# A change to a kernel

A Trainium2 kernel in raw Bass. Each change is traced through the code before it is run; then its result is given, and at the end why.

## The inputs

From the reference program:

~~~python
kernel_name = 'mk_cond_resid_d2_seqx_r4_4a8c89'
_drawn_inputs = setup_inputs
def setup_inputs(seed: int=0):
    np.random.seed(seed)
    _w = jnp.asarray
    def _rec_inputs():
        import jax
        import jax.numpy as jnp
        _rk = jax.random.key(seed)
        x = -7.109e-05 + 0.9999 * jax.random.normal(jax.random.fold_in(_rk, 1), (128, 64, 512), jnp.float32)
        _lenS = 64 - jax.random.randint(jax.random.fold_in(_rk, 7), (128,), 0, max(1, 64 // 4) + 1, jnp.int32)
        _lenS2 = 64 - jax.random.randint(jax.random.fold_in(_rk, 8), (128,), 0, max(1, 64 // 4) + 1, jnp.int32)
        itok_B_0_7 = jax.random.randint(jax.random.fold_in(_rk, 11), (128,), 0, 8, jnp.int32)
        itok_B_1_198 = jax.random.randint(jax.random.fold_in(_rk, 12), (128,), 1, 199, jnp.int32)
        return (x, itok_B_0_7, itok_B_1_198)
    x, itok_B_0_7, itok_B_1_198 = _rec_inputs()
    def _L0_cond_setup():
        import jax, jax.numpy as jnp
        import numpy as np
        B, C, D, T, N_SUBJECTS = (128, 64, 64, 512, 8)
        key = jax.random.key(seed)
        kx, ks, kw = jax.random.split(key, 3)
        x = jax.random.normal(kx, (B, C, T), dtype=jnp.float32)
        subjects = jax.random.randint(ks, (B,), 0, N_SUBJECTS, dtype=jnp.int64)
        weights = jax.random.normal(kw, (N_SUBJECTS, C, D), dtype=jnp.float32) * (1.0 / C ** 0.5)
        return {'x': x, 'subjects': subjects, 'weights': weights}
    _L0_cond_all = _L0_cond_setup()
    _L0_cond_in = {k: v for k, v in _L0_cond_all.items() if k in ('weights',)}
    del _L0_cond_all
    def _L1_cond_setup():
        import jax, jax.numpy as jnp
        import numpy as np
        B, C, T = (128, 64, 512)
        S, D = (200, 64)
        key = jax.random.key(seed)
        k1, k2, k3 = jax.random.split(key, 3)
        x = jax.random.normal(k1, (B, C, T), dtype=jnp.float32)
        conditions = jax.random.randint(k2, (B,), 0, S, dtype=jnp.int64)
        weights = jax.random.normal(k3, (S, C, D), dtype=jnp.float32) / jnp.sqrt(jnp.float32(C))
        return {'x': x, 'conditions': conditions, 'weights': weights}
    _L1_cond_all = _L1_cond_setup()
    _L1_cond_in = {k: v for k, v in _L1_cond_all.items() if k in ('weights',)}
    del _L1_cond_all
    return {'x': x, 'itok_B_0_7': itok_B_0_7, 'itok_B_1_198': itok_B_1_198, 'L0_cond_weights': _L0_cond_in['weights'], 'L1_cond_weights': _L1_cond_in['weights']}
def setup_inputs(seed=0):
    import zlib
    import numpy as np
    out = dict(_drawn_inputs(seed))
    spreads = {}
    factors = {}
    for name, (base, spread) in spreads.items():
        noise = np.random.default_rng([zlib.crc32(name.encode()), seed]).standard_normal(out[name].shape)
        drawn = base * np.exp(spread * noise) if base else spread * noise
        out[name] = jnp.asarray(drawn.astype(out[name].dtype))
    for name, factor in factors.items():
        out[name] = (out[name] * factor).astype(out[name].dtype)
    return out
~~~

## The kernel

This version passes the check below.

~~~python
import concourse.bass as bass
from concourse import mybir
from contextlib import ExitStack
def kernel_body(
    nc: bass.Bass,
    x_dram: bass.AP,
    subject_dram: bass.AP,
    cond_dram: bass.AP,
    w0_dram: bass.AP,
    w1_dram: bass.AP,
    out_dram: bass.AP,
):
    fp32 = mybir.dt.float32
    i32 = mybir.dt.int32
    ALU = mybir.AluOpType
    B, C, T = x_dram.shape
    S0 = w0_dram.shape[0]
    P = 2 * C
    J = 2
    Q = C // J
    SLOT = 4
    SLOTS = B // SLOT
    UNIT = 2 * SLOT
    UNITS = B // UNIT
    BANK = 512
    assert B == P and T == BANK and UNIT * C == BANK
    ROWS = S0 * C // P
    BLOCKS = [(0, 1), (1, 3), (4, 4), (8, 4), (12, 4)]
    M_COLUMNS = 4
    M_RING = 8
    M_BANK = 6
    Y_RING = 3
    TURN = 8
    TURNS = C // TURN
    W1_RING = 4
    POOL = mybir.EngineType.Pool
    HALVES = [slice(0, C), slice(C, P)]
    QUARTERS = [slice(r * Q, (r + 1) * Q) for r in range(SLOT)]
    x_view = x_dram.rearrange("(s b) (p j) t -> (b p) s (j t)", b=SLOT, j=J)
    out_view = out_dram.rearrange("(p h) c t -> (h c) p t", h=2)
    ctx = ExitStack()
    with ctx:
        def sb(name, shape, dt):
            return ctx.enter_context(nc.sbuf_tensor(name, shape, dt))
        def sem(name):
            return ctx.enter_context(nc.semaphore(name))
        xy = sb("xy", [P, SLOTS, J * T], fp32)
        w0_rows = sb("w0_rows", [P, ROWS, C], fp32)
        w0t = sb("w0t", [P, S0 * C], fp32)
        w1_rows = sb("w1_rows", [B, C, C], fp32)
        w1 = sb("w1", [P, UNITS * SLOT, C], fp32)
        w0b = sb("w0b", [P, UNITS * SLOT, C], fp32)
        m = sb("m", [P, 2, M_RING, J, C], fp32)
        ident = sb("ident", [P, P], fp32)
        cond = sb("cond", [B, 1], i32)
        subjects = sb("subjects", [1, B], i32)
        psum = ctx.enter_context(nc.psum_tensor("psum", [P, 8, BANK], fp32))
        w0_psum = psum[0:C, 7, :]
        s_cond = sem("s_cond")
        s_subjects = sem("s_subjects")
        s_w0_rows = sem("s_w0_rows")
        s_gather = sem("s_gather")
        s_zeros = sem("s_zeros")
        s_ident = sem("s_ident")
        s_w0_turned = sem("s_w0_turned")
        s_w0t = sem("s_w0t")
        s_w1_plus = sem("s_w1_plus")
        s_w1_turned = sem("s_w1_turned")
        s_w1_v = sem("s_w1_v")
        s_w1_s = sem("s_w1_s")
        s_w0b = sem("s_w0b")
        s_m_psum = sem("s_m_psum")
        s_m_v = sem("s_m_v")
        s_m_s = sem("s_m_s")
        s_y_psum = sem("s_y_psum")
        s_y_v = sem("s_y_v")
        s_y_s = sem("s_y_s")
        s_x = [sem(f"s_x{n}") for n in range(UNITS)]
        s_out = [sem(f"s_out{n}") for n in range(UNITS)]
        block = ctx.enter_context(nc.Block())
        @block.sync
        def _(sp):
            for v in range(UNITS):
                sp.dma_start(xy[:, 2 * v:2 * v + 2, :], x_view[:, 2 * v:2 * v + 2, :]).then_inc(s_x[v], 16)
            for v in range(UNITS):
                sp.wait_ge(s_y_v, SLOT * (v + 1))
                sp.wait_ge(s_y_s, SLOT * (v + 1))
                sp.dma_start(out_view[:, SLOT * v:SLOT * (v + 1), :],
                             xy[:, 2 * v:2 * v + 2, :].rearrange("q s (h t) -> q (s h) t", h=2)
                             ).then_inc(s_out[v], 16)
            for v in range(UNITS):
                sp.wait_ge(s_out[v], 16)
        @block.gpsimd
        def _(pool):
            nc.gpsimd.memset(ident[:, :], 0.0).then_inc(s_zeros, 1)
            pool.wait_ge(s_zeros, 1)
            nc.gpsimd.affine_select(out=ident[:, :], in_=ident[:, :], compare_op=ALU.not_equal, fill=1.0,
                                    base=0, pattern=[[-1, P]], channel_multiplier=1).then_inc(s_ident, 1)
            pool.wait_ge(s_cond, 16)
            nc.gpsimd.indirect_dma_start(
                out=w1_rows[:, :, :].rearrange("b d e -> b (d e)"), out_offset=None,
                in_=w1_dram.rearrange("s d e -> s (d e)"),
                in_offset=bass.IndirectOffsetOnAxis(ap=cond[:, 0:1], axis=0)).then_inc(s_gather, 16)
            pool.wait_ge(s_subjects, 16)
            for first in range(0, B, 2 * UNIT):
                _, picked = nc.values_load_multi_w_load_instructions(
                    subjects[0:1, first:first + 2 * UNIT], engines=(POOL,), min_val=0, max_val=S0 - 1,
                    skip_runtime_bounds_check_because="subjects index the 8 matrices")
                if first == 0:
                    pool.wait_ge(s_gather, 16)
                    pool.wait_ge(s_w0t, 4)
                for n in range(2 * UNIT):
                    v, odd, r = (first + n) // UNIT, n // SLOT % 2, n % SLOT
                    nc.gpsimd.tensor_copy(w0b[HALVES[odd], v * SLOT + r, :],
                                          w0t[HALVES[odd], bass.ds(picked[n] * C, C)]).then_inc(s_w0b, 1)
        @block.tensor
        def _(pe):
            pe.wait_ge(s_ident, 1)
            pe.wait_ge(s_w0_rows, 16)
            for z in range(ROWS):
                last = nc.tensor.transpose(w0_psum[:, z * P:(z + 1) * P], w0_rows[:, z, :], ident[:, :])
            last.then_inc(s_w0_turned, 1)
            of = ident[:, :].rearrange("q (v o r) -> q o v r", o=2, r=SLOT)
            pe.wait_ge(s_w1_plus, 1)
            for n in range(TURNS):
                if n >= W1_RING:
                    before = n - W1_RING
                    pe.wait_ge((s_w1_v, s_w1_s)[before % 2], before // 2 + 1)
                for z in range(TURN):
                    for odd, rows in enumerate(HALVES):
                        last = nc.tensor.matmul(psum[rows, n % W1_RING, z * C:(z + 1) * C],
                                                w1_rows[:, :, n * TURN + z], of[:, odd, :, :],
                                                start=True, stop=True)
                last.then_inc(s_w1_turned, 1)
            def products(k):
                first, n = BLOCKS[k]
                pe.wait_ge(s_w0b, UNIT * (first + n))
                if k >= 1:
                    pe.wait_ge(s_m_v, k)
                    pe.wait_ge(s_m_s, k)
                for v in range(first, first + n):
                    for j in range(J):
                        for r in range(SLOT):
                            for odd, rows in enumerate(HALVES):
                                at = (v % M_COLUMNS * J + j) * C
                                last = nc.tensor.matmul(psum[QUARTERS[r], M_BANK + odd, at:at + C],
                                                        w0b[rows, v * SLOT + r, j * Q:(j + 1) * Q],
                                                        w1[rows, v * SLOT + r, :], start=True, stop=True)
                last.then_inc(s_m_psum, 1)
            def apply(k):
                first, n = BLOCKS[k]
                pe.wait_ge(s_m_v, k + 1)
                pe.wait_ge(s_m_s, k + 1)
                for v in range(first, first + n):
                    pe.wait_ge(s_x[v], 16)
                    for a in range(2):
                        step = 2 * v + a
                        if step >= Y_RING:
                            pe.wait_ge(s_y_v, 2 * (step - Y_RING + 1))
                            pe.wait_ge(s_y_s, 2 * (step - Y_RING + 1))
                        for j in range(J):
                            for h in range(2):
                                r = 2 * a + h
                                for odd, columns in enumerate(HALVES):
                                    last = nc.tensor.matmul(psum[columns, 2 * (step % Y_RING) + h, :],
                                                            m[QUARTERS[r], odd, v % M_RING, j, :],
                                                            xy[QUARTERS[r], 2 * v + odd, j * T:(j + 1) * T],
                                                            start=j == 0, stop=j == J - 1)
                        last.then_inc(s_y_psum, 1)
            pe.wait_ge(s_w1_v, TURNS // 2)
            pe.wait_ge(s_w1_s, TURNS // 2)
            products(0)
            for k in range(len(BLOCKS)):
                if k + 1 < len(BLOCKS):
                    products(k + 1)
                apply(k)
        def copy_w1(eng, copy, done, n):
            eng.wait_ge(s_w1_turned, n + 1)
            copy(w1[:, :, n * TURN:(n + 1) * TURN],
                 psum[:, n % W1_RING, :].rearrange("q (k p) -> q p k", k=TURN)).then_inc(done, 1)
        def copy_m(eng, copy, done, odd, k):
            first, n = BLOCKS[k]
            eng.wait_ge(s_m_psum, k + 1)
            if first + n > M_RING:
                eng.wait_ge(s_y_psum, 2 * (first + n - M_RING))
            at = first % M_COLUMNS * J * C
            copy(m[:, odd, first % M_RING:first % M_RING + n, :, :].rearrange("q v j e -> q (v j e)"),
                 psum[:, M_BANK + odd, at:at + n * J * C]).then_inc(done, 1)
        def copy_y(eng, copy, done, odd, step):
            v, a = step // 2, step % 2
            eng.wait_ge(s_y_psum, step + 1)
            if a == 0:
                eng.wait_ge(s_y_psum, step + 2)
            for h in range(2):
                copy(xy[HALVES[h], 2 * v + odd, a * T:(a + 1) * T],
                     psum[HALVES[odd], 2 * (step % Y_RING) + h, :]).then_inc(done, 1)
        def copies(eng, copy, w1_done, m_done, y_done, odd):
            for n in range(odd, TURNS, 2):
                copy_w1(eng, copy, w1_done, n)
            copy_m(eng, copy, m_done, odd, 0)
            copy_m(eng, copy, m_done, odd, 1)
            for k, (first, n) in enumerate(BLOCKS):
                for step in range(2 * first, 2 * (first + n)):
                    copy_y(eng, copy, y_done, odd, step)
                if k + 2 < len(BLOCKS):
                    copy_m(eng, copy, m_done, odd, k + 2)
        @block.vector
        def _(dve):
            dve.wait_ge(s_ident, 1)
            dve.wait_ge(s_w0_turned, 1)
            turned = w0_psum.rearrange("q (y j s k) -> q j s k y", y=J, j=J, s=S0)
            one = ident[0:C, 0:C].rearrange("q (o k y j) -> q j o k y", o=1, y=J, j=J)
            for rows in HALVES:
                for j in range(J):
                    nc.vector.tensor_tensor(
                        w0t[rows, :].rearrange("q (s j k y) -> q j s k y", s=S0, j=J, y=J)[:, j, :, :, :],
                        turned[:, j, :, :, :],
                        one[:, j, :, :, :].to_broadcast((C, S0, Q // J, J)), ALU.add).then_inc(s_w0t, 1)
            dve.wait_ge(s_gather, 16)
            diagonal = w1_rows[:, :, :].rearrange("b d e -> b (d e)")[:, ::C + 1]
            nc.vector.tensor_scalar_add(diagonal, diagonal, 1.0).then_inc(s_w1_plus, 1)
            copies(dve, nc.vector.tensor_copy, s_w1_v, s_m_v, s_y_v, 0)
        @block.scalar
        def _(act):
            act.dma_start(cond[:, :], cond_dram.rearrange("(b o) -> b o", o=1)).then_inc(s_cond, 16)
            act.dma_start(w0_rows[:, :, :], w0_dram.rearrange("s (k j) d -> (s k) j d", j=ROWS)
                          ).then_inc(s_w0_rows, 16)
            act.dma_start(subjects[:, :], subject_dram.rearrange("(o b) -> o b", o=1)).then_inc(s_subjects, 16)
            copies(act, nc.scalar.copy, s_w1_s, s_m_s, s_y_s, 1)
_INS = ['x', 'itok_B_0_7', 'itok_B_1_198', 'L0_cond_weights', 'L1_cond_weights']
_OUTS = [((128, 64, 512), 'float32')]
def kernel(**inputs):
    import numpy as _np
    import concourse.bacc as _bacc
    from concourse import mybir as _mybir
    from concourse.bass_utils import run_bass_kernel_spmd as _run
    nc = _bacc.Bacc("TRN2", target_bir_lowering=False, num_devices=1)
    arrays, args = {}, []
    for name in _INS:
        a = _np.ascontiguousarray(inputs[name])
        arrays[f"in_{name}_dram"] = a
        args.append(nc.dram_tensor(f"in_{name}_dram", a.shape, _mybir.dt.from_np(a.dtype), kind="ExternalInput").ap())
    for i, (shape, dtype) in enumerate(_OUTS):
        dt = _mybir.dt.from_np(_np.dtype(dtype))
        args.append(nc.dram_tensor(f"out_{i}_dram", shape, dt, kind="ExternalOutput").ap())
    kernel_body(nc, *args)
    r = _run(nc, [arrays], core_ids=[0])
    got = tuple(r.results[0][f"out_{i}_dram"] for i in range(len(_OUTS)))
    return got[0]
~~~

## The check

Each version is built for the chip and then run in the instruction-level simulator with its race detector on. The run must end, and the outputs must be finite and agree with the reference within bounds. A version can fail by a data race, a semaphore race, a deadlock, NaN or inf, wrong values, a read of memory that it has not written, or a refusal by the build. The simulator fills memory that was never written with NaN and refuses most reads of bytes that still belong to an earlier tile.

## Change 1, to the kernel above

~~~diff
--- before.py
+++ after.py
@@ -32,7 +32,7 @@
     Y_RING = 3
     TURN = 8
     TURNS = C // TURN
-    W1_RING = 4
+    W1_RING = 3
     POOL = mybir.EngineType.Pool
     HALVES = [slice(0, C), slice(C, P)]
     QUARTERS = [slice(r * Q, (r + 1) * Q) for r in range(SLOT)]
@@ -60,6 +60,7 @@
         s_subjects = sem("s_subjects")
         s_w0_rows = sem("s_w0_rows")
         s_gather = sem("s_gather")
+        s_gather_sent = sem("s_gather_sent")
         s_zeros = sem("s_zeros")
         s_ident = sem("s_ident")
         s_w0_turned = sem("s_w0_turned")
@@ -77,16 +78,27 @@
         s_y_s = sem("s_y_s")
         s_x = [sem(f"s_x{n}") for n in range(UNITS)]
         s_out = [sem(f"s_out{n}") for n in range(UNITS)]
+        def y_place(v):
+            if v == 0:
+                return w1_rows[:, 0:2 * J * T // C, :].rearrange("q (s a) e -> q s (a e)", s=2)
+            return xy[:, 2 * v - 2:2 * v, :]
         block = ctx.enter_context(nc.Block())
         @block.sync
         def _(sp):
-            for v in range(UNITS):
-                sp.dma_start(xy[:, 2 * v:2 * v + 2, :], x_view[:, 2 * v:2 * v + 2, :]).then_inc(s_x[v], 16)
+            def load(s, n):
+                sp.dma_start(xy[:, s:s + n, :], x_view[:, s:s + n, :]).then_inc(s_x[s // 2], 16)
+            sp.dma_start(cond[:, :], cond_dram.rearrange("(b o) -> b o", o=1)).then_inc(s_cond, 16)
+            load(0, 2)
+            load(2, 1)
+            sp.wait_ge(s_gather_sent, 1)
+            load(3, 1)
+            for v in range(2, UNITS):
+                load(2 * v, 2)
             for v in range(UNITS):
                 sp.wait_ge(s_y_v, SLOT * (v + 1))
                 sp.wait_ge(s_y_s, SLOT * (v + 1))
                 sp.dma_start(out_view[:, SLOT * v:SLOT * (v + 1), :],
-                             xy[:, 2 * v:2 * v + 2, :].rearrange("q s (h t) -> q (s h) t", h=2)
+                             y_place(v).rearrange("q s (h t) -> q (s h) t", h=2)
                              ).then_inc(s_out[v], 16)
             for v in range(UNITS):
                 sp.wait_ge(s_out[v], 16)
@@ -100,7 +112,8 @@
             nc.gpsimd.indirect_dma_start(
                 out=w1_rows[:, :, :].rearrange("b d e -> b (d e)"), out_offset=None,
                 in_=w1_dram.rearrange("s d e -> s (d e)"),
-                in_offset=bass.IndirectOffsetOnAxis(ap=cond[:, 0:1], axis=0)).then_inc(s_gather, 16)
+                in_offset=bass.IndirectOffsetOnAxis(ap=cond[:, 0:1], axis=0),
+                engine_sem=s_gather_sent).then_inc(s_gather, 16)
             pool.wait_ge(s_subjects, 16)
             for first in range(0, B, 2 * UNIT):
                 _, picked = nc.values_load_multi_w_load_instructions(
@@ -120,17 +133,15 @@
             for z in range(ROWS):
                 last = nc.tensor.transpose(w0_psum[:, z * P:(z + 1) * P], w0_rows[:, z, :], ident[:, :])
             last.then_inc(s_w0_turned, 1)
-            of = ident[:, :].rearrange("q (v o r) -> q o v r", o=2, r=SLOT)
             pe.wait_ge(s_w1_plus, 1)
             for n in range(TURNS):
                 if n >= W1_RING:
-                    before = n - W1_RING
-                    pe.wait_ge((s_w1_v, s_w1_s)[before % 2], before // 2 + 1)
+                    pe.wait_ge(s_w1_v, n - W1_RING + 1)
+                    pe.wait_ge(s_w1_s, n - W1_RING + 1)
                 for z in range(TURN):
-                    for odd, rows in enumerate(HALVES):
-                        last = nc.tensor.matmul(psum[rows, n % W1_RING, z * C:(z + 1) * C],
-                                                w1_rows[:, :, n * TURN + z], of[:, odd, :, :],
-                                                start=True, stop=True)
+                    bank = 2 * (n % W1_RING) + z // 4
+                    last = nc.tensor.transpose(psum[0:C, bank, (z % 4) * B:(z % 4 + 1) * B],
+                                               w1_rows[:, :, n * TURN + z], ident[:, :])
                 last.then_inc(s_w1_turned, 1)
             def products(k):
                 first, n = BLOCKS[k]
@@ -152,7 +163,7 @@
                 pe.wait_ge(s_m_v, k + 1)
                 pe.wait_ge(s_m_s, k + 1)
                 for v in range(first, first + n):
-                    pe.wait_ge(s_x[v], 16)
+                    pe.wait_ge(s_x[v], 32 if v == 1 else 16)
                     for a in range(2):
                         step = 2 * v + a
                         if step >= Y_RING:
@@ -167,17 +178,19 @@
                                                             xy[QUARTERS[r], 2 * v + odd, j * T:(j + 1) * T],
                                                             start=j == 0, stop=j == J - 1)
                         last.then_inc(s_y_psum, 1)
-            pe.wait_ge(s_w1_v, TURNS // 2)
-            pe.wait_ge(s_w1_s, TURNS // 2)
+            pe.wait_ge(s_w1_v, TURNS)
+            pe.wait_ge(s_w1_s, TURNS)
             products(0)
             for k in range(len(BLOCKS)):
                 if k + 1 < len(BLOCKS):
                     products(k + 1)
                 apply(k)
-        def copy_w1(eng, copy, done, n):
+        def copy_w1(eng, copy, done, odd, n):
             eng.wait_ge(s_w1_turned, n + 1)
-            copy(w1[:, :, n * TURN:(n + 1) * TURN],
-                 psum[:, n % W1_RING, :].rearrange("q (k p) -> q p k", k=TURN)).then_inc(done, 1)
+            bank = 2 * (n % W1_RING)
+            turned = psum[0:C, bank:bank + 2, :].rearrange("q y (k v o r) -> q o v r (y k)", k=4, o=2, r=SLOT)
+            copy(w1[HALVES[odd], :, n * TURN:(n + 1) * TURN].rearrange("q (v r) k -> q v r k", r=SLOT),
+                 turned[:, odd, :, :, :]).then_inc(done, 1)
         def copy_m(eng, copy, done, odd, k):
             first, n = BLOCKS[k]
             eng.wait_ge(s_m_psum, k + 1)
@@ -189,14 +202,12 @@
         def copy_y(eng, copy, done, odd, step):
             v, a = step // 2, step % 2
             eng.wait_ge(s_y_psum, step + 1)
-            if a == 0:
-                eng.wait_ge(s_y_psum, step + 2)
             for h in range(2):
-                copy(xy[HALVES[h], 2 * v + odd, a * T:(a + 1) * T],
+                copy(y_place(v)[HALVES[h], odd, a * T:(a + 1) * T],
                      psum[HALVES[odd], 2 * (step % Y_RING) + h, :]).then_inc(done, 1)
         def copies(eng, copy, w1_done, m_done, y_done, odd):
-            for n in range(odd, TURNS, 2):
-                copy_w1(eng, copy, w1_done, n)
+            for n in range(TURNS):
+                copy_w1(eng, copy, w1_done, odd, n)
             copy_m(eng, copy, m_done, odd, 0)
             copy_m(eng, copy, m_done, odd, 1)
             for k, (first, n) in enumerate(BLOCKS):
@@ -222,7 +233,6 @@
             copies(dve, nc.vector.tensor_copy, s_w1_v, s_m_v, s_y_v, 0)
         @block.scalar
         def _(act):
-            act.dma_start(cond[:, :], cond_dram.rearrange("(b o) -> b o", o=1)).then_inc(s_cond, 16)
             act.dma_start(w0_rows[:, :, :], w0_dram.rearrange("s (k j) d -> (s k) j d", j=ROWS)
                           ).then_inc(s_w0_rows, 16)
             act.dma_start(subjects[:, :], subject_dram.rearrange("(o b) -> o b", o=1)).then_inc(s_subjects, 16)
~~~

### Trace

1. The hunks, in order.
- `W1_RING` goes from 4 to 3; this is the PSUM ring for the w1 turns.
- New semaphore `s_gather_sent`.
- New `y_place(v)`: `w1_rows[:, 0:32, :]` for v = 0, else `xy[:, 2v-2:2v, :]`. SP takes over the `cond` load and splits unit 1's x load into two DMAs on `s_x[1]`, with a wait on `s_gather_sent` between them. The store reads `y_place(v)`.
- The gather gains `engine_sem=s_gather_sent`.
- The w1 turns become transposes into `psum[0:C, bank, ...]`, with `bank = 2 * (n % W1_RING) + z // 4`. Both `s_w1_v` and `s_w1_s` are waited on.
- `apply` waits `s_x[1] >= 32`.
- The wait before `products(0)` becomes `TURNS` = 8. `copy_w1` gains `odd` and reads two banks.
- `copy_y` loses the wait on `step + 2` and writes `y_place(v)`. Both engines now run every turn.
- ACT loses the `cond` load.

2. Constants: C = 64, P = B = 128, Q = 32, SLOTS = 32, UNIT = 8, UNITS = 16, TURNS = 8. There is no new tensor, so no space sum is needed.

3. `cond` and the gate. SP issues the `cond` DMA first, with `then_inc(s_cond, 16)`, and Pool waits `s_cond >= 16` before the gather. Can `sp.wait_ge(s_gather_sent, 1)` close a cycle? The gather depends only on `s_zeros` and `s_cond`, and the `cond` DMA precedes the SP wait, so no cycle exists. How `engine_sem` increments is not in the printed lines and the Trainium skill does not say, so the verdict does not rest on it.

4. `s_x[1]`. `load(2, 1)` and `load(3, 1)` both map to `s_x[2 // 2]` = `s_x[3 // 2]` = `s_x[1]`, for a total of 32. The Trainium skill, "DMA: Bandwidth & Descriptors", warns that with two DMAs in flight on one semaphore a partial count can be filled by the later DMA. The wait here is `32 if v == 1 else 16`, the full sum of both DMAs, so that line closes the suspicion.

5. PE turns, by hand. Each transpose takes `w1_rows[:, :, e]`, of shape [128 b, 64 d], and writes [64 d, 128 b] at columns `(z % 4) * 128`. Four of them fill 512 fp32 columns, one bank.
- n = 0 uses banks 0 and 1, n = 1 banks 2 and 3, n = 2 banks 4 and 5.
- n = 3 returns to banks 0 and 1 and waits `s_w1_v >= 1`, `s_w1_s >= 1`.
- n = 7 uses banks 2 and 3 and waits 5 on each, which covers the copies of turn 4, the previous user.

Each engine now increments once per turn, so the final count is 8, matching `TURNS`. The highest bank is 5, clear of `M_BANK` (6 and 7) and of `w0_psum` in bank 7. The PE side of the ring is ordered.

6. Values of `copy_w1`. The column inside a bank is k·128 + b, with b = v·8 + o·4 + r. The split `(k v o r)` gives 4·16·2·4 = 512. `(y k)` is z = 4y + k with a uniform step of 128, since y steps 512. The destination `w1[HALVES[odd], v*4+r, n*8+z]` receives W1[b][d][e] on partition d, the layout `products` reads. For odd = 1, ACT reads partitions 0–63 and writes partitions 64–127. The indices agree.

7. Who reads those banks, and when? `copies` now runs `for n in range(TURNS): copy_w1(eng, copy, w1_done, odd, n)` on both engines. The only wait in `copy_w1` is `eng.wait_ge(s_w1_turned, n + 1)`.
- n = 0: DVE reads `turned[:, 0, ...]` from `psum[0:C, 0:2, :]`, and ACT reads `turned[:, 1, ...]` from the same `psum[0:C, 0:2, :]`.
- DVE takes columns 0–3, 8–11 and so on; ACT takes columns 4–7, 12–15 and so on. Both read partitions 0–63 (quadrants 0 and 1) of banks 0 and 1.

Does anything order the two reads? DVE waits on neither `s_w1_s` nor anything ACT raises before turn 3, and ACT does not wait on `s_w1_v`. One increment of `s_w1_turned` releases both. DVE has finished its `s_w1_plus` add by then, and ACT has only two DMA issues ahead, so both are parked on that wait.

The Trainium skill, "PSUM — Partial Sum Buffer", states that two engines on one bank and quadrant at once raise a collision error. It includes a ScalarE read against a VectorE read, and disjoint columns of the bank. Before the change, `range(odd, TURNS, 2)` gave each turn's bank to one engine only. That separation is gone, so an unordered bank conflict exists at n = 0 and repeats at every turn through n = 7.

8. Do the other PSUM readers share a quadrant? `copy_y` reads `psum[HALVES[odd], ...]`, so DVE is on partitions 0–63 and ACT on 64–127, which are different quadrants. `copy_m` reads bank `M_BANK + odd`, a different bank per engine. Neither conflicts.

9. `y_place(0)` over `w1_rows`. The slice is `2 * J * T // C` = 32 rows, or 2048 elements, viewed as [2, 1024]. Its earlier accessors are the gather, the diagonal add and the PE transposes. The first write waits `s_y_psum >= 1`, raised by a matmul after PE passed `s_w1_v >= 8`. That count follows `s_w1_turned` = 8 on the last transpose, so the reads are over. The store of v = 0 waits `s_y_v >= 4` and `s_y_s >= 4`, by which point all eight [64, 512] pieces are written.

10. The removed wait and `y_place(v)` for v ≥ 1.
- v = 1, step 2: writes slots 0 and 1 after `s_y_psum >= 3`. Unit 0's x was read in steps 0 and 1, which are complete because matmuls finish in program order, as the Trainium skill, "TensorE: Matmul & The Clock Gate", states.
- v = 8, step 16: writes slots 14 and 15, unit 7's x, after count 17.
- v = 15: writes slots 28 and 29.

Each store reads a place that no later copy rewrites: the store of v reads slots 2v−2 and 2v−1, while unit v+1 writes 2v and 2v+1. The x load into those slots was waited on by PE through `s_x[v-1]` earlier in the chain. The `step + 2` wait is therefore no longer needed.

Without that wait, could PE still be writing the bank being read? Step s uses banks 2(s % 3) + h, the copy waits for its completion, and reuse waits `2 * (step - Y_RING + 1)` on both engines, which closes it.

11. Weighing. Steps 3 to 6 and 8 to 10 close on printed lines, except for the unseen behaviour of `engine_sem`. Step 7 leaves a DVE read and an ACT read of banks 0 and 1, quadrants 0 and 1, with no ordering between them on any schedule. It is met at the first `copy_w1`, before any product or output, so it ranks ahead of any wrong value it might cause. The remaining doubt is whether the detector treats two reads of one bank as a conflict. The forecast is a PSUM bank conflict reported as a data race.

Verdict before the run: it fails with a data race (chance of passing: 27 in 100).

### Result

The version failed with a data race.

~~~text
PsumBankConflict: PSUM bank conflict (core 0): Activation READ(psum) and the earlier DVE READ(psum) both use PSUM bank 0, partitions 0-31, and nothing orders them: the earlier instruction is DVE instruction #6 and engine Activation is only synchronized with DVE instructions through #5.
Prior Instruction I-2142 : DVE TensorCopy wait:S[s_w1_turned]>=1 out=[dt.float32@w1_set:[[4096, 64], [64, 64], [1, 8]]] in=[dt.float32@psum_set:[[4096, 64], [8, 16], [1, 4], [128, 8]]]  update:S[s_w1_v]++1
Current Instruction I-2270 : ACT TensorCopy wait:S[s_w1_turned]>=1 out=[dt.float32@w1_set+262144:[[4096, 64], [64, 64], [1, 8]]] in=[dt.float32@psum_set+4:[[4096, 64], [8, 16], [1, 4], [128, 8]]]  update:S[s_w1_s]++1
~~~

## Trying a fix

Step 7 found it: DVE instruction #6 (I-2142) and I-2270 are the n = 0 `copy_w1` reads of bank 0, both released by `s_w1_turned` >= 1. ACT must wait for DVE's same-turn `s_w1_v` count; the two may still work on different turns.

~~~diff
--- before.py
+++ after.py
@@ -188,4 +188,6 @@
         def copy_w1(eng, copy, done, odd, n):
             eng.wait_ge(s_w1_turned, n + 1)
+            if odd:
+                eng.wait_ge(s_w1_v, n + 1)
             bank = 2 * (n % W1_RING)
             turned = psum[0:C, bank:bank + 2, :].rearrange("q y (k v o r) -> q o v r (y k)", k=4, o=2, r=SLOT)
~~~

ACT's read of turn n now follows DVE's. DVE's next turn uses other banks, and its return three turns later follows PE's wait for `s_w1_s` >= n + 1, so the reverse order also holds. DVE waits on no later ACT count, so no cycle arises. The unprinted behaviour of `engine_sem` and faults after turn 0 remain the risk; a pass is likely. Chance of passing: 88 in 100.

The patched version passed the check.

The pass confirms that ordering ACT's `copy_w1` behind DVE's same-turn copy ends the conflict in the simulator; the patched version was not run on a chip. It is a cure: the unordered reads are gone. Given up is the overlap of the two copies within one turn; DVE may still run ahead on other banks. The gate, the split load and `y_place` passed together, and none is proven alone.

## Why change 1 failed

The deciding rule is on the PSUM page that step 7 cites: VectorE and ScalarE must not use one bank and quadrant at once, even read against read on disjoint columns. That page gives error status 1004 and mostly wrong read data, so overlapping copies would harm a chip too (not run). Before the change, the alternating `range(odd, TURNS, 2)` protected these lines by giving each turn's single bank to one engine.

The trace in hindsight. Step 7 decided it, and it holds. The result settles step 11's doubt: the detector counts two unordered reads of one bank and quadrant by different engines as a conflict. Step 3 left open how `engine_sem` increments; the passing run shows that SP's wait for `s_gather_sent` is met in the simulator. The patched version leaves the gate, the split load, `y_place` and the removed `step + 2` wait as they were, and its pass agrees with steps 3, 4, 9 and 10; on a chip they are not run.

To carry over. When a change redivides PSUM evacuation between VectorE and ScalarE, list the bank and 32-partition quadrant that each copy reads. Two engines whose accesses to one bank and quadrant nothing orders conflict even when both only read and their columns are disjoint.
